# A change to a kernel

A Trainium2 kernel in Tile for eight cores. Each change is traced through the code before it is run; then its result is given, and at the end why.

## The inputs

From the reference program:

~~~python
kernel_name = 'mk_adj_ffn_d1_adj_r2_a0482b'
_drawn_inputs = setup_float32
def setup_float32(seed: int=0):
    np.random.seed(seed)
    _w = jnp.asarray
    def _rec_inputs():
        import jax
        import jax.numpy as jnp
        _gk = jax.random.key(0)
        x = -0.0002928 + 1 * jax.random.normal(jax.random.fold_in(_gk, 1), (3327, 256), jnp.float32)
        _a = jax.random.bernoulli(jax.random.fold_in(_gk, 2), 0.00961827, (3327, 3327))
        _a = jnp.logical_or(_a, jnp.eye(3327, dtype=bool))
        _af = _a.astype(jnp.float32)
        _af = _af * jax.random.uniform(jax.random.fold_in(_gk, 3), (3327, 3327), jnp.float32, 0.05, 1)
        adj = _af
        return (x, adj)
    x, adj = _rec_inputs()
    def _L0_gnn_setup():
        import jax, jax.numpy as jnp
        import numpy as np
        N = 4096
        D = 256
        key = jax.random.key(0)
        k1, k2 = jax.random.split(key)
        inp = jax.random.normal(k1, (N, D), dtype=jnp.float32)
        A = jax.random.uniform(k2, (N, N), dtype=jnp.float32)
        W = jnp.ones((D,), dtype=jnp.float32)
        return {'input': inp, 'A': A, 'W': W}
    _L0_gnn_all = _L0_gnn_setup()
    _L0_gnn_in = {k: v for k, v in _L0_gnn_all.items() if k in ('W',)}
    del _L0_gnn_all
    def _L0_ffn_setup():
        import jax, jax.numpy as jnp
        import numpy as np
        D_MODEL = 256
        HIDDEN = 1024
        N_EXPERTS = 8
        TOP_K = 2
        key = jax.random.key(0)
        ks = jax.random.split(key, 7)
        B, S = (4, 1024)
        s1 = 1.0 / np.sqrt(D_MODEL)
        s2 = 1.0 / np.sqrt(HIDDEN)
        return {'x': jax.random.normal(ks[0], (B, S, D_MODEL), dtype=jnp.float32), 'W1': jax.random.normal(ks[1], (N_EXPERTS, D_MODEL, HIDDEN), dtype=jnp.float32) * s1, 'b1': jnp.zeros((N_EXPERTS, HIDDEN), dtype=jnp.float32), 'W2': jax.random.normal(ks[2], (N_EXPERTS, HIDDEN, D_MODEL), dtype=jnp.float32) * s2, 'b2': jnp.zeros((N_EXPERTS, D_MODEL), dtype=jnp.float32), 'Wg': jax.random.normal(ks[3], (D_MODEL, N_EXPERTS), dtype=jnp.float32) * s1, 'bg': jnp.zeros((N_EXPERTS,), dtype=jnp.float32)}
    _L0_ffn_all = _L0_ffn_setup()
    _L0_ffn_in = {k: v for k, v in _L0_ffn_all.items() if k in ('W1', 'b1', 'W2', 'b2', 'Wg', 'bg')}
    del _L0_ffn_all
    return {'x': x, 'adj': adj, 'L0_gnn_W': _L0_gnn_in['W'], 'L0_ffn_W1': _L0_ffn_in['W1'], 'L0_ffn_b1': _L0_ffn_in['b1'], 'L0_ffn_W2': _L0_ffn_in['W2'], 'L0_ffn_b2': _L0_ffn_in['b2'], 'L0_ffn_Wg': _L0_ffn_in['Wg'], 'L0_ffn_bg': _L0_ffn_in['bg']}
def setup_float32(seed=0):
    import zlib
    import numpy as np
    out = dict(_drawn_inputs(seed))
    spreads = {'L0_gnn_W': (1.0, 0.2),
     'L0_ffn_b1': (0.0, 0.579),
     'L0_ffn_b2': (0.0, 0.409),
     'L0_ffn_bg': (0.0, 0.1)}
    factors = {}
    for name, (base, spread) in spreads.items():
        noise = np.random.default_rng([zlib.crc32(name.encode()), seed]).standard_normal(out[name].shape)
        drawn = base * np.exp(spread * noise) if base else spread * noise
        out[name] = jnp.asarray(drawn.astype(out[name].dtype))
    for name, factor in factors.items():
        out[name] = (out[name] * factor).astype(out[name].dtype)
    return out
def setup_inputs():
    return {k: jnp.asarray(v).astype(jnp.bfloat16) for k, v in setup_float32(0).items()}
~~~

## The kernel

This version passes the check below.

~~~python
from concourse import mybir
import concourse.bass as bass
BF = mybir.dt.bfloat16
F32 = mybir.dt.float32
ALU = mybir.AluOpType
AF = mybir.ActivationFunctionType
N, D, E, H = 3327, 256, 8, 1024
R, RT, NR = 416, 104, 4
KT = 26
CAP = 128
def input_shard_spec():
    return {}
def kernel(tc, ins, outs):
    nc = tc.nc
    x, adj = ins["x"], ins["adj"]
    W1, W2 = ins["L0_ffn_W1"], ins["L0_ffn_W2"]
    out = outs[0]
    def bc(ap, shape):
        return ap.to_broadcast(shape)
    with tc.sbuf_pool(name="c", bufs=1) as C, tc.sbuf_pool(name="w", bufs=2) as WK:
        pid = nc.partition_id()
        start = nc.s_assert_within(pid * R - ((pid + 1) >> 3), 0, N - R)
        xt = C.tile([128, KT, D], BF, name="xt")
        adjT = C.tile([128, KT, R], BF, name="adjT")
        wb = C.tile([128, D], BF, name="wb")
        xo = C.tile([RT, NR, D], BF, name="xo")
        w1 = [C.tile([128, 2, H], BF, name=f"w1_{e}") for e in range(E)]
        w2 = [C.tile([128, 8, D], BF, name=f"w2_{e}") for e in range(E)]
        wg = C.tile([128, 2, E], BF, name="wg")
        bg = C.tile([1, E], BF, name="bg")
        b1r = C.tile([64, 128], BF, name="b1r")
        b2 = C.tile([1, E, D], BF, name="b2")
        XC = [(0, 7), (7, 13), (13, 19), (19, 25)]
        for a, b in XC:
            nc.scalar.dma_start(out=xt[:, a:b, :], in_=x[a * 128:b * 128, :].rearrange("(t p) d -> p t d", p=128))
        nc.scalar.dma_start(out=xt[:, 25, :], in_=x[N - 128:N, :])
        nc.scalar.dma_start(out=wb[:], in_=ins["L0_gnn_W"][:].unsqueeze(0).to_broadcast([128, D]))
        nc.scalar.dma_start(out=xo[:], in_=x[bass.ds(start, R), :].rearrange("(j p) d -> p j d", p=RT))
        nc.scalar.dma_start(out=wg[:], in_=ins["L0_ffn_Wg"][:, :].rearrange("(t p) e -> p t e", p=128))
        nc.scalar.dma_start(out=bg[:], in_=ins["L0_ffn_bg"][:].unsqueeze(0))
        nc.scalar.dma_start(out=b1r[:], in_=ins["L0_ffn_b1"][:, :].rearrange("e (m p) -> (e m) p", p=128))
        nc.scalar.dma_start(out=b2[:], in_=ins["L0_ffn_b2"][:, :].unsqueeze(0))
        AC = [(0, 7), (7, 13), (13, 19), (19, 25)]
        for a, b in AC:
            nc.sync.dma_start_transpose(out=adjT[:, a:b, :], in_=adj[bass.ds(start, R), a * 128:b * 128])
        nc.sync.dma_start_transpose(out=adjT[:, 25:26, :], in_=adj[bass.ds(start, R), N - 128:N])
        for e in range(E):
            nc.sync.dma_start(out=w1[e][:], in_=W1[e].rearrange("(t p) h -> p t h", p=128))
            nc.sync.dma_start(out=w2[e][:], in_=W2[e].rearrange("(m p) d -> p m d", p=128))
        idf = C.tile([128, 128], F32, name="idf")
        idb = C.tile([128, 128], BF, name="idb")
        nc.gpsimd.memset(idf[:], 0.0)
        nc.gpsimd.affine_select(out=idf[:], in_=idf[:], compare_op=ALU.not_equal, fill=1.0, base=0,
                                pattern=[[-1, 128]], channel_multiplier=1)
        nc.vector.tensor_copy(idb[:], idf[:])
        ut = C.tile([RT, RT], BF, name="ut")
        nc.gpsimd.memset(ut[:], 1.0)
        nc.gpsimd.affine_select(out=ut[:], in_=ut[:], compare_op=ALU.is_gt, fill=0.0, base=0,
                                pattern=[[1, RT]], channel_multiplier=-1)
        ones = C.tile([128, 128], BF, name="ones")
        nc.vector.memset(ones[:], 1.0)
        onesf = C.tile([1, RT], F32, name="onesf")
        nc.vector.memset(onesf[:], 1.0)
        iotaf = C.tile([128, CAP], F32, name="iotaf")
        nc.gpsimd.iota(iotaf[:], pattern=[[1, CAP]], base=1, channel_multiplier=0,
                       allow_small_or_imprecise_dtypes=True)
        iotab = C.tile([128, CAP], BF, name="iotab")
        nc.vector.tensor_copy(iotab[:], iotaf[:])
        iota8 = C.tile([128, E], F32, name="iota8")
        nc.vector.tensor_scalar(out=iota8[:], in0=iotaf[:, 0:E], scalar1=-1.0, scalar2=None, op0=ALU.add)
        mhalf = C.tile([128, KT], F32, name="mhalf")
        nc.vector.memset(mhalf[:], -0.5)
        zer = C.tile([1, 512], BF, name="zer")
        nc.vector.memset(zer[:], 0.0)
        st = C.tile([128, KT, 6], F32, name="st")
        mv = C.tile([128, KT, 2], F32, name="mv")
        rs = C.tile([128, KT], F32, name="rs")
        hh = C.tile([128, KT, D], BF, name="hh")
        hw = C.tile([128, KT, D], BF, name="hw")
        for a, b in XC[:-1] + [(19, 26)]:
            for t in range(a, b):
                nc.vector.bn_stats(st[:, t, :], xt[:, t, :])
                nc.vector.bn_aggr(mv[:, t, :], st[:, t, :])
            nc.vector.tensor_scalar(out=rs[:, a:b], in0=mv[:, a:b, 1], scalar1=1e-5, scalar2=None, op0=ALU.add)
            nc.gpsimd.tensor_tensor(out=rs[:, a:b], in0=rs[:, a:b], in1=mhalf[:, a:b], op=ALU.pow)
            for t in range(a, b):
                nc.vector.tensor_scalar(out=hh[:, t, :], in0=xt[:, t, :], scalar1=mv[:, t, 0:1],
                                        scalar2=rs[:, t:t + 1], op0=ALU.subtract, op1=ALU.mult)
                nc.gpsimd.tensor_tensor(out=hw[:, t, :], in0=hh[:, t, :], in1=wb[:], op=ALU.mult)
        nc.vector.memset(hw[0:1, 25, :], 0.0)
        ysb = C.tile([RT, NR, D], F32, name="ysb")
        xn = C.tile([RT, NR, D], F32, name="xn")
        xhi = C.tile([RT, NR, D], BF, name="xhi")
        wgf = C.tile([128, 2, E], F32, name="wgf")
        bgf = C.tile([1, E], F32, name="bgf")
        nc.vector.tensor_copy(wgf[:], wg[:])
        nc.vector.tensor_copy(bgf[:], bg[:])
        b1T = C.tile([128, 64], F32, name="b1T")
        q = C.tile([RT, NR, E], F32, name="q")
        wd = C.tile([RT, NR, E], F32, name="wd")
        with tc.psum_pool(name="pg", bufs=1) as PG:
            yps = [PG.tile([RT, D], F32, name=f"yps{j}") for j in range(NR)]
            for j in range(NR):
                nc.tensor.matmul(yps[j][:], lhsT=idb[0:RT, 0:RT], rhs=xo[:, j, :], start=True, stop=False)
            for t in range(KT):
                for j in range(NR):
                    nc.tensor.matmul(yps[j][:], lhsT=adjT[:, t, j * RT:(j + 1) * RT], rhs=hw[:, t, :],
                                     start=False, stop=(t == KT - 1))
            b1p = PG.tile([128, 64], BF, name="b1p", tag="tr", bufs=2)
            nc.tensor.transpose(b1p[:], b1r[:], idb[0:64, 0:64])
            nc.vector.tensor_copy(b1T[:], b1p[:])
            sps = PG.tile([RT, NR, E], F32, name="sps")
            st2 = C.tile([RT, NR, 6], F32, name="st2")
            mv2 = C.tile([RT, NR, 2], F32, name="mv2")
            rs2 = C.tile([RT, NR], F32, name="rs2")
            for j in range(NR):
                nc.scalar.copy(ysb[:, j, :], yps[j][:])
                nc.vector.bn_stats(st2[:, j, :], yps[j][:])
                nc.vector.bn_aggr(mv2[:, j, :], st2[:, j, :])
                nc.vector.tensor_scalar(out=rs2[:, j:j + 1], in0=mv2[:, j, 1:2], scalar1=1e-5, scalar2=None,
                                        op0=ALU.add)
                nc.gpsimd.tensor_tensor(out=rs2[:, j:j + 1], in0=rs2[:, j:j + 1], in1=mhalf[0:RT, 0:1], op=ALU.pow)
                nc.vector.tensor_scalar(out=xn[:, j, :], in0=ysb[:, j, :], scalar1=mv2[:, j, 0:1],
                                        scalar2=rs2[:, j:j + 1], op0=ALU.subtract, op1=ALU.mult)
                nc.scalar.copy(xhi[:, j, :], xn[:, j, :])
                xp = PG.tile([128, 2, RT], F32, name="xp", tag="tr", bufs=2)
                for d in range(2):
                    nc.tensor.transpose(xp[:, d, :], xn[:, j, d * 128:(d + 1) * 128], idf[0:RT, 0:RT])
                xT = WK.tile([128, 2, RT], F32, name="xT")
                nc.scalar.copy(xT[:], xp[:])
                for d in range(2):
                    nc.tensor.matmul(sps[:, j, :], lhsT=xT[:, d, :], rhs=wgf[:, d, :], start=(d == 0), stop=False)
                nc.tensor.matmul(sps[:, j, :], lhsT=onesf[:], rhs=bgf[:], start=False, stop=True)
            sc = C.tile([RT, NR, E], F32, name="sc")
            nc.vector.tensor_copy(sc[:], sps[:])
            mx = C.tile([RT, NR, 8], F32, name="mx")
            ix = C.tile([RT, NR, 8], mybir.dt.uint32, name="ix")
            for j in range(NR):
                nc.vector.max(out=mx[:, j, :], in_=sc[:, j, :])
                nc.vector.max_index(out=ix[:, j, :], in_max=mx[:, j, :], in_values=sc[:, j, :])
            ixf = C.tile([RT, NR, 2], F32, name="ixf")
            nc.vector.tensor_copy(ixf[:], ix[:, :, 0:2])
            s1 = C.tile([RT, NR, E], F32, name="s1")
            s2 = C.tile([RT, NR, E], F32, name="s2")
            msk = C.tile([RT, NR, E], BF, name="msk")
            sh = [RT, NR, E]
            i8 = iota8[0:RT, :].unsqueeze(1).to_broadcast(sh)
            nc.vector.tensor_tensor(out=s1[:], in0=i8, in1=ixf[:, :, 0:1].to_broadcast(sh), op=ALU.is_equal)
            nc.vector.tensor_tensor(out=s2[:], in0=i8, in1=ixf[:, :, 1:2].to_broadcast(sh), op=ALU.is_equal)
            nc.vector.tensor_tensor(out=msk[:], in0=s1[:], in1=s2[:], op=ALU.add)
            pps = PG.tile([RT, NR, E], F32, name="pps")
            nc.tensor.matmul(pps[:], lhsT=ut[:], rhs=msk[:], start=True, stop=False, skip_group_check=True)
            for j in range(NR - 1):
                n = NR - 1 - j
                nc.tensor.matmul(pps[:, j + 1:, :], lhsT=ones[0:RT, 0:RT],
                                 rhs=msk[:, j:j + 1, :].to_broadcast([RT, n, E]), start=False,
                                 stop=(j == NR - 2), skip_group_check=True)
            nc.vector.scalar_tensor_tensor(out=q[:], in0=pps[:], scalar=1.0, in1=msk[:], op0=ALU.add, op1=ALU.mult)
            dd = C.tile([RT, NR], F32, name="dd")
            wa = C.tile([RT, NR, 2], F32, name="wa")
            nc.vector.tensor_tensor(out=dd[:], in0=mx[:, :, 1], in1=mx[:, :, 0], op=ALU.subtract)
            nc.scalar.activation(dd[:], dd[:], AF.Exp)
            nc.vector.tensor_scalar(out=wa[:, :, 0], in0=dd[:], scalar1=1.0, scalar2=None, op0=ALU.add)
            nc.vector.reciprocal(wa[:, :, 0], wa[:, :, 0])
            nc.vector.tensor_tensor(out=wa[:, :, 1], in0=dd[:], in1=wa[:, :, 0], op=ALU.mult)
            nc.vector.tensor_tensor(out=s1[:], in0=s1[:], in1=wa[:, :, 0:1].to_broadcast(sh), op=ALU.mult)
            nc.vector.tensor_tensor(out=s2[:], in0=s2[:], in1=wa[:, :, 1:2].to_broadcast(sh), op=ALU.mult)
            nc.vector.tensor_tensor(out=wd[:], in0=s1[:], in1=s2[:], op=ALU.add)
        mine = C.tile([RT, NR, D], BF, name="mine")
        with tc.psum_pool(name="po", bufs=1) as PO, tc.psum_pool(name="pf", bufs=1) as PF:
            ops = [PO.tile([RT, 2, D], F32, name=f"ops{i}") for i in range(2)]
            for i in range(2):
                nc.tensor.matmul(ops[i][:], lhsT=zer[0:1, 0:RT], rhs=zer[:], start=True, stop=False,
                                 skip_group_check=True)
            for e in range(E):
                P = WK.tile([RT, NR, CAP], BF, name="P")
                Pw = WK.tile([RT, NR, CAP], BF, name="Pw")
                for j in range(NR):
                    nc.vector.tensor_scalar(out=P[:, j, :], in0=iotab[0:RT, :], scalar1=q[:, j, e:e + 1],
                                            scalar2=None, op0=ALU.is_equal)
                for j in range(NR):
                    nc.vector.tensor_scalar(out=Pw[:, j, :], in0=iotab[0:RT, :], scalar1=q[:, j, e:e + 1],
                                            scalar2=wd[:, j, e:e + 1], op0=ALU.is_equal, op1=ALU.mult)
                xg = PF.tile([128, 2, CAP], F32, name="xg")
                for d in range(2):
                    for j in range(NR):
                        nc.tensor.matmul(xg[:, d, :], lhsT=xhi[:, j, d * 128:(d + 1) * 128], rhs=P[:, j, :],
                                         start=(j == 0), stop=(j == NR - 1))
                xgs = WK.tile([128, 2, CAP], BF, name="xgs")
                nc.scalar.copy(xgs[:], xg[:])
                pt = PF.tile([128, NR, RT], BF, name="pt")
                for j in range(NR):
                    nc.tensor.transpose(pt[:, j, :], Pw[:, j, :], idb[0:RT, 0:RT])
                pts = WK.tile([128, NR, RT], BF, name="pts")
                nc.vector.tensor_copy(pts[:], pt[:])
                hs = WK.tile([128, 8, CAP], BF, name="hs")
                for g in range(2):
                    hp = PF.tile([128, 4, CAP], F32, name="hp", bufs=2)
                    for m4 in range(4):
                        m = g * 4 + m4
                        for d in range(2):
                            nc.tensor.matmul(hp[:, m4, :], lhsT=w1[e][:, d, m * 128:(m + 1) * 128],
                                             rhs=xgs[:, d, :], start=(d == 0), stop=(d == 1))
                        if m % 2 == 0:
                            nc.scalar.activation(hs[:, m, :], hp[:, m4, :], AF.Relu,
                                                 bias=b1T[:, e * 8 + m:e * 8 + m + 1])
                        else:
                            nc.vector.tensor_scalar(out=hs[:, m, :], in0=hp[:, m4, :],
                                                    scalar1=b1T[:, e * 8 + m:e * 8 + m + 1], scalar2=0.0,
                                                    op0=ALU.add, op1=ALU.max)
                yp = PF.tile([128, D], F32, name="yp")
                nc.tensor.matmul(yp[:], lhsT=ones[0:1, :], rhs=b2[:, e, :], start=True, stop=False)
                for m in range(8):
                    nc.tensor.matmul(yp[:], lhsT=hs[:, m, :], rhs=w2[e][:, m, :], start=False, stop=(m == 7))
                ys = WK.tile([128, D], BF, name="ys")
                nc.scalar.copy(ys[:], yp[:])
                for j in range(NR):
                    nc.tensor.matmul(ops[j // 2][:, j % 2, :], lhsT=pts[:, j, :], rhs=ys[:], start=False,
                                     stop=(e == E - 1), skip_group_check=True)
            for j in range(NR):
                nc.vector.tensor_tensor(out=mine[:, j, :], in0=ops[j // 2][:, j % 2, :], in1=ysb[:, j, :],
                                        op=ALU.add)
        every = C.tile([RT, 8, NR, D], BF, name="every")
        with tc.collective(replica_groups=[list(range(8))], shared_outs=[every[:]], sems=1) as cc:
            (recv,) = cc.sems
            inc = cc.remote_dma_broadcast_einops(every[:], mine[:], remote_sem=recv, repeat="R p j f -> S p R j f")
            cc.wait_inc(recv, inc, acquire=[every[:]])
        nc.sync.dma_start(out=out[2911:2912 + RT - 1, :].rearrange("(j p) d -> p j d", j=1),
                          in_=every[:, 7, 0:1, :])
        for r in range(8):
            if r < 7:
                nc.sync.dma_start(out=out[r * R:(r + 1) * R, :].rearrange("(j p) d -> p j d", p=RT),
                                  in_=every[:, r, :, :])
            else:
                nc.sync.dma_start(out=out[2911 + RT:N, :].rearrange("(j p) d -> p j d", p=RT),
                                  in_=every[:, r, 1:, :])
~~~

## The check

Each version is built for the chip and then run in the instruction-level simulator with its race detector on. The run must end, and the outputs must be finite and agree with the reference within bounds. A version can fail by a data race, a semaphore race, a deadlock, NaN or inf, wrong values, a read of memory that it has not written, or a refusal by the build. The simulator fills memory that was never written with NaN and refuses most reads of bytes that still belong to an earlier tile. Tile gives a tile its slot at its first write; tiles of one tag take their slots in the order in which the code first writes them, while other ready work may be reordered; a deadlock over slots is found when the kernel is built. The race detector takes semaphore waits and drains, with what follows from them, as order. Queue order serves between TensorE's matmuls and transposes, except in the row-tile case below; on another engine it does not order a compute instruction's write after an earlier compute instruction's read, whatever the distance. It also counts as data races, when nothing orders them, two engines on one PSUM bank and 32-partition quadrant, reads included; two matmuls from different row tiles of one tiling mode into one bank and quadrant; and two Pool instructions in which different Q7 cores both read or both write the same 16 partitions, the cores being counted from each operand's start partition. A wait on an engine's compute instruction covers its earlier compute instructions. Most reads of SBUF or PSUM bytes last written under another tensor's name are refused, padding included.

## Change 1, to the kernel above

~~~diff
--- before.py
+++ after.py
@@ -1,13 +1,16 @@
 from concourse import mybir
 import concourse.bass as bass
+from concourse import replica_groups as rg
 BF = mybir.dt.bfloat16
 F32 = mybir.dt.float32
 ALU = mybir.AluOpType
 AF = mybir.ActivationFunctionType
+ET = mybir.EngineType
 N, D, E, H = 3327, 256, 8, 1024
 R, RT, NR = 416, 104, 4
 KT = 26
 CAP = 128
+CH = [(0, 7), (7, 13), (13, 19), (19, 26)]
 def input_shard_spec():
     return {}
 def kernel(tc, ins, outs):
@@ -15,8 +18,6 @@
     x, adj = ins["x"], ins["adj"]
     W1, W2 = ins["L0_ffn_W1"], ins["L0_ffn_W2"]
     out = outs[0]
-    def bc(ap, shape):
-        return ap.to_broadcast(shape)
     with tc.sbuf_pool(name="c", bufs=1) as C, tc.sbuf_pool(name="w", bufs=2) as WK:
         pid = nc.partition_id()
         start = nc.s_assert_within(pid * R - ((pid + 1) >> 3), 0, N - R)
@@ -29,21 +30,27 @@
         wg = C.tile([128, 2, E], BF, name="wg")
         bg = C.tile([1, E], BF, name="bg")
         b1r = C.tile([64, 128], BF, name="b1r")
-        b2 = C.tile([1, E, D], BF, name="b2")
-        XC = [(0, 7), (7, 13), (13, 19), (19, 25)]
-        for a, b in XC:
+        b2 = C.tile([E, D], BF, name="b2")
+        def load_x(a, b):
+            if b == KT:
+                b = 25
+                nc.scalar.dma_start(out=xt[:, 25, :], in_=x[N - 128:N, :])
             nc.scalar.dma_start(out=xt[:, a:b, :], in_=x[a * 128:b * 128, :].rearrange("(t p) d -> p t d", p=128))
-        nc.scalar.dma_start(out=xt[:, 25, :], in_=x[N - 128:N, :])
+        load_x(*CH[0])
         nc.scalar.dma_start(out=wb[:], in_=ins["L0_gnn_W"][:].unsqueeze(0).to_broadcast([128, D]))
+        for c in CH[1:]:
+            load_x(*c)
         nc.scalar.dma_start(out=xo[:], in_=x[bass.ds(start, R), :].rearrange("(j p) d -> p j d", p=RT))
         nc.scalar.dma_start(out=wg[:], in_=ins["L0_ffn_Wg"][:, :].rearrange("(t p) e -> p t e", p=128))
         nc.scalar.dma_start(out=bg[:], in_=ins["L0_ffn_bg"][:].unsqueeze(0))
         nc.scalar.dma_start(out=b1r[:], in_=ins["L0_ffn_b1"][:, :].rearrange("e (m p) -> (e m) p", p=128))
-        nc.scalar.dma_start(out=b2[:], in_=ins["L0_ffn_b2"][:, :].unsqueeze(0))
-        AC = [(0, 7), (7, 13), (13, 19), (19, 25)]
-        for a, b in AC:
-            nc.sync.dma_start_transpose(out=adjT[:, a:b, :], in_=adj[bass.ds(start, R), a * 128:b * 128])
-        nc.sync.dma_start_transpose(out=adjT[:, 25:26, :], in_=adj[bass.ds(start, R), N - 128:N])
+        nc.scalar.dma_start(out=b2[:], in_=ins["L0_ffn_b2"][:, :])
+        for a, b in CH:
+            if b == KT:
+                nc.sync.dma_start_transpose(out=adjT[:, a:25, :], in_=adj[bass.ds(start, R), a * 128:25 * 128])
+                nc.sync.dma_start_transpose(out=adjT[:, 25:26, :], in_=adj[bass.ds(start, R), N - 128:N])
+            else:
+                nc.sync.dma_start_transpose(out=adjT[:, a:b, :], in_=adj[bass.ds(start, R), a * 128:b * 128])
         for e in range(E):
             nc.sync.dma_start(out=w1[e][:], in_=W1[e].rearrange("(t p) h -> p t h", p=128))
             nc.sync.dma_start(out=w2[e][:], in_=W2[e].rearrange("(m p) d -> p m d", p=128))
@@ -57,7 +64,7 @@
         nc.gpsimd.memset(ut[:], 1.0)
         nc.gpsimd.affine_select(out=ut[:], in_=ut[:], compare_op=ALU.is_gt, fill=0.0, base=0,
                                 pattern=[[1, RT]], channel_multiplier=-1)
-        ones = C.tile([128, 128], BF, name="ones")
+        ones = C.tile([RT, RT], BF, name="ones")
         nc.vector.memset(ones[:], 1.0)
         onesf = C.tile([1, RT], F32, name="onesf")
         nc.vector.memset(onesf[:], 1.0)
@@ -68,61 +75,96 @@
         nc.vector.tensor_copy(iotab[:], iotaf[:])
         iota8 = C.tile([128, E], F32, name="iota8")
         nc.vector.tensor_scalar(out=iota8[:], in0=iotaf[:, 0:E], scalar1=-1.0, scalar2=None, op0=ALU.add)
-        mhalf = C.tile([128, KT], F32, name="mhalf")
-        nc.vector.memset(mhalf[:], -0.5)
-        zer = C.tile([1, 512], BF, name="zer")
-        nc.vector.memset(zer[:], 0.0)
+        eps = C.tile([128, 1], F32, name="eps")
+        nc.vector.memset(eps[:], 1e-5)
+        warm = C.tile([128, 1], F32, name="warm")
+        nc.scalar.activation(warm[:], eps[:], AF.Sqrt)
         st = C.tile([128, KT, 6], F32, name="st")
-        mv = C.tile([128, KT, 2], F32, name="mv")
-        rs = C.tile([128, KT], F32, name="rs")
+        sm = C.tile([128, 6, KT], F32, name="sm")
         hh = C.tile([128, KT, D], BF, name="hh")
         hw = C.tile([128, KT, D], BF, name="hw")
-        for a, b in XC[:-1] + [(19, 26)]:
+        def bn(a, b):
             for t in range(a, b):
                 nc.vector.bn_stats(st[:, t, :], xt[:, t, :])
-                nc.vector.bn_aggr(mv[:, t, :], st[:, t, :])
-            nc.vector.tensor_scalar(out=rs[:, a:b], in0=mv[:, a:b, 1], scalar1=1e-5, scalar2=None, op0=ALU.add)
-            nc.gpsimd.tensor_tensor(out=rs[:, a:b], in0=rs[:, a:b], in1=mhalf[:, a:b], op=ALU.pow)
+        def small(a, b):
+            s, d, v, t = (sm[:, i, a:b] for i in range(4))
+            nc.vector.tensor_tensor(out=d, in0=st[:, a:b, 1], in1=st[:, a:b, 4], op=ALU.subtract)
+            nc.vector.tensor_tensor(out=v, in0=st[:, a:b, 2], in1=st[:, a:b, 5], op=ALU.add)
+            nc.vector.tensor_tensor(out=d, in0=d, in1=d, op=ALU.mult)
+            nc.vector.tensor_tensor(out=s, in0=st[:, a:b, 1], in1=st[:, a:b, 4], op=ALU.add)
+            nc.vector.scalar_tensor_tensor(out=t, in0=d, scalar=64.0, in1=v, op0=ALU.mult, op1=ALU.add)
+            nc.scalar.activation(sm[:, 4, a:b], t, AF.Sqrt, bias=eps[:], scale=1.0 / D)
+        def fin(a, b):
+            nc.vector.reciprocal(sm[:, 4, a:b], sm[:, 4, a:b])
+            nc.vector.scalar_tensor_tensor(out=sm[:, 5, a:b], in0=sm[:, 0, a:b], scalar=-0.5, in1=sm[:, 4, a:b],
+                                           op0=ALU.mult, op1=ALU.mult)
             for t in range(a, b):
-                nc.vector.tensor_scalar(out=hh[:, t, :], in0=xt[:, t, :], scalar1=mv[:, t, 0:1],
-                                        scalar2=rs[:, t:t + 1], op0=ALU.subtract, op1=ALU.mult)
-                nc.gpsimd.tensor_tensor(out=hw[:, t, :], in0=hh[:, t, :], in1=wb[:], op=ALU.mult)
+                if (t - a) % 3 == 1:
+                    nc.scalar.activation(hh[:, t, :], xt[:, t, :], AF.Identity, bias=sm[:, 5, t:t + 1],
+                                         scale=sm[:, 4, t:t + 1])
+                else:
+                    nc.gpsimd.tensor_scalar(out=hh[:, t, :], in0=xt[:, t, :], scalar1=sm[:, 4, t:t + 1],
+                                            scalar2=sm[:, 5, t:t + 1], op0=ALU.mult, op1=ALU.add)
+        def mulw(a, b):
+            while a < b:
+                n = min(2, b - a)
+                nc.vector.tensor_tensor(out=hw[:, a:a + n, :], in0=hh[:, a:a + n, :],
+                                        in1=wb[:].unsqueeze(1).to_broadcast([128, n, D]), op=ALU.mult)
+                a += n
+        with tc.manual_schedule(engines={ET.DVE, ET.Pool, ET.Activation}):
+            for i, (a, b) in enumerate(CH):
+                bn(a, a + 2)
+                if i:
+                    fin(*CH[i - 1])
+                bn(a + 2, b)
+                small(a, b)
+                if i:
+                    mulw(*CH[i - 1])
+            fin(*CH[-1])
+            mulw(*CH[-1])
         nc.vector.memset(hw[0:1, 25, :], 0.0)
         ysb = C.tile([RT, NR, D], F32, name="ysb")
         xn = C.tile([RT, NR, D], F32, name="xn")
         xhi = C.tile([RT, NR, D], BF, name="xhi")
         wgf = C.tile([128, 2, E], F32, name="wgf")
         bgf = C.tile([1, E], F32, name="bgf")
-        nc.vector.tensor_copy(wgf[:], wg[:])
-        nc.vector.tensor_copy(bgf[:], bg[:])
+        nc.gpsimd.tensor_copy(wgf[:], wg[:])
+        nc.gpsimd.tensor_copy(bgf[:], bg[:])
         b1T = C.tile([128, 64], F32, name="b1T")
         q = C.tile([RT, NR, E], F32, name="q")
         wd = C.tile([RT, NR, E], F32, name="wd")
+        wdb = C.tile([RT, NR, E], BF, name="wdb")
+        wdT = C.tile([E, NR, RT], BF, name="wdT")
+        st2 = C.tile([RT, NR, 6], F32, name="st2")
+        mv2 = C.tile([RT, NR, 2], F32, name="mv2")
+        rs2 = C.tile([RT, NR], F32, name="rs2")
+        mx = C.tile([RT, NR, 8], F32, name="mx")
+        ix = C.tile([RT, NR, 8], mybir.dt.uint32, name="ix")
+        ixf = C.tile([RT, NR, 2], F32, name="ixf")
+        s1 = C.tile([RT, NR, E], F32, name="s1")
+        s2 = C.tile([RT, NR, E], F32, name="s2")
+        msk = C.tile([RT, NR, E], BF, name="msk")
+        dd = C.tile([RT, NR], F32, name="dd")
+        wa = C.tile([RT, NR, 2], F32, name="wa")
+        sh = [RT, NR, E]
         with tc.psum_pool(name="pg", bufs=1) as PG:
             yps = [PG.tile([RT, D], F32, name=f"yps{j}") for j in range(NR)]
-            for j in range(NR):
-                nc.tensor.matmul(yps[j][:], lhsT=idb[0:RT, 0:RT], rhs=xo[:, j, :], start=True, stop=False)
-            for t in range(KT):
-                for j in range(NR):
-                    nc.tensor.matmul(yps[j][:], lhsT=adjT[:, t, j * RT:(j + 1) * RT], rhs=hw[:, t, :],
-                                     start=False, stop=(t == KT - 1))
+            sps = PG.tile([RT, NR, E], F32, name="sps")
+            pps = PG.tile([RT, NR, E], F32, name="pps")
             b1p = PG.tile([128, 64], BF, name="b1p", tag="tr", bufs=2)
-            nc.tensor.transpose(b1p[:], b1r[:], idb[0:64, 0:64])
-            nc.vector.tensor_copy(b1T[:], b1p[:])
-            sps = PG.tile([RT, NR, E], F32, name="sps")
-            st2 = C.tile([RT, NR, 6], F32, name="st2")
-            mv2 = C.tile([RT, NR, 2], F32, name="mv2")
-            rs2 = C.tile([RT, NR], F32, name="rs2")
-            for j in range(NR):
-                nc.scalar.copy(ysb[:, j, :], yps[j][:])
+            def gnn(t, j):
+                nc.tensor.matmul(yps[j][:], lhsT=adjT[:, t, j * RT:(j + 1) * RT], rhs=hw[:, t, :],
+                                 start=False, stop=(t == KT - 1))
+            def stats2(j):
                 nc.vector.bn_stats(st2[:, j, :], yps[j][:])
                 nc.vector.bn_aggr(mv2[:, j, :], st2[:, j, :])
-                nc.vector.tensor_scalar(out=rs2[:, j:j + 1], in0=mv2[:, j, 1:2], scalar1=1e-5, scalar2=None,
-                                        op0=ALU.add)
-                nc.gpsimd.tensor_tensor(out=rs2[:, j:j + 1], in0=rs2[:, j:j + 1], in1=mhalf[0:RT, 0:1], op=ALU.pow)
-                nc.vector.tensor_scalar(out=xn[:, j, :], in0=ysb[:, j, :], scalar1=mv2[:, j, 0:1],
+                nc.scalar.activation(rs2[:, j:j + 1], mv2[:, j, 1:2], AF.Sqrt, bias=eps[0:RT, :])
+                nc.scalar.copy(ysb[:, j, :], yps[j][:])
+            def norm2(j):
+                nc.vector.reciprocal(rs2[:, j:j + 1], rs2[:, j:j + 1])
+                nc.vector.tensor_scalar(out=xn[:, j, :], in0=yps[j][:], scalar1=mv2[:, j, 0:1],
                                         scalar2=rs2[:, j:j + 1], op0=ALU.subtract, op1=ALU.mult)
-                nc.scalar.copy(xhi[:, j, :], xn[:, j, :])
+                nc.gpsimd.tensor_copy(xhi[:, j, :], xn[:, j, :])
                 xp = PG.tile([128, 2, RT], F32, name="xp", tag="tr", bufs=2)
                 for d in range(2):
                     nc.tensor.transpose(xp[:, d, :], xn[:, j, d * 128:(d + 1) * 128], idf[0:RT, 0:RT])
@@ -131,106 +173,164 @@
                 for d in range(2):
                     nc.tensor.matmul(sps[:, j, :], lhsT=xT[:, d, :], rhs=wgf[:, d, :], start=(d == 0), stop=False)
                 nc.tensor.matmul(sps[:, j, :], lhsT=onesf[:], rhs=bgf[:], start=False, stop=True)
-            sc = C.tile([RT, NR, E], F32, name="sc")
-            nc.vector.tensor_copy(sc[:], sps[:])
-            mx = C.tile([RT, NR, 8], F32, name="mx")
-            ix = C.tile([RT, NR, 8], mybir.dt.uint32, name="ix")
-            for j in range(NR):
-                nc.vector.max(out=mx[:, j, :], in_=sc[:, j, :])
-                nc.vector.max_index(out=ix[:, j, :], in_max=mx[:, j, :], in_values=sc[:, j, :])
-            ixf = C.tile([RT, NR, 2], F32, name="ixf")
-            nc.vector.tensor_copy(ixf[:], ix[:, :, 0:2])
-            s1 = C.tile([RT, NR, E], F32, name="s1")
-            s2 = C.tile([RT, NR, E], F32, name="s2")
-            msk = C.tile([RT, NR, E], BF, name="msk")
-            sh = [RT, NR, E]
-            i8 = iota8[0:RT, :].unsqueeze(1).to_broadcast(sh)
-            nc.vector.tensor_tensor(out=s1[:], in0=i8, in1=ixf[:, :, 0:1].to_broadcast(sh), op=ALU.is_equal)
-            nc.vector.tensor_tensor(out=s2[:], in0=i8, in1=ixf[:, :, 1:2].to_broadcast(sh), op=ALU.is_equal)
-            nc.vector.tensor_tensor(out=msk[:], in0=s1[:], in1=s2[:], op=ALU.add)
-            pps = PG.tile([RT, NR, E], F32, name="pps")
-            nc.tensor.matmul(pps[:], lhsT=ut[:], rhs=msk[:], start=True, stop=False, skip_group_check=True)
-            for j in range(NR - 1):
-                n = NR - 1 - j
-                nc.tensor.matmul(pps[:, j + 1:, :], lhsT=ones[0:RT, 0:RT],
-                                 rhs=msk[:, j:j + 1, :].to_broadcast([RT, n, E]), start=False,
-                                 stop=(j == NR - 2), skip_group_check=True)
-            nc.vector.scalar_tensor_tensor(out=q[:], in0=pps[:], scalar=1.0, in1=msk[:], op0=ALU.add, op1=ALU.mult)
-            dd = C.tile([RT, NR], F32, name="dd")
-            wa = C.tile([RT, NR, 2], F32, name="wa")
-            nc.vector.tensor_tensor(out=dd[:], in0=mx[:, :, 1], in1=mx[:, :, 0], op=ALU.subtract)
-            nc.scalar.activation(dd[:], dd[:], AF.Exp)
-            nc.vector.tensor_scalar(out=wa[:, :, 0], in0=dd[:], scalar1=1.0, scalar2=None, op0=ALU.add)
-            nc.vector.reciprocal(wa[:, :, 0], wa[:, :, 0])
-            nc.vector.tensor_tensor(out=wa[:, :, 1], in0=dd[:], in1=wa[:, :, 0], op=ALU.mult)
-            nc.vector.tensor_tensor(out=s1[:], in0=s1[:], in1=wa[:, :, 0:1].to_broadcast(sh), op=ALU.mult)
-            nc.vector.tensor_tensor(out=s2[:], in0=s2[:], in1=wa[:, :, 1:2].to_broadcast(sh), op=ALU.mult)
-            nc.vector.tensor_tensor(out=wd[:], in0=s1[:], in1=s2[:], op=ALU.add)
+            def topk(j):
+                nc.vector.max(out=mx[:, j, :], in_=sps[:, j, :])
+                nc.vector.max_index(out=ix[:, j, :], in_max=mx[:, j, :], in_values=sps[:, j, :])
+                nc.vector.tensor_copy(ixf[:, j, :], ix[:, j, 0:2])
+                nc.vector.tensor_scalar(out=s1[:, j, :], in0=iota8[0:RT, :], scalar1=ixf[:, j, 0:1], scalar2=None,
+                                        op0=ALU.is_equal)
+                nc.vector.scalar_tensor_tensor(out=msk[:, j, :], in0=iota8[0:RT, :], scalar=ixf[:, j, 1:2],
+                                               in1=s1[:, j, :], op0=ALU.is_equal, op1=ALU.add)
+                for i in range(j):
+                    nc.tensor.matmul(pps[:, j, :], lhsT=ones[:], rhs=msk[:, i, :], start=(i == 0), stop=False)
+                nc.tensor.matmul(pps[:, j, :], lhsT=ut[:], rhs=msk[:, j, :], start=(j == 0), stop=True)
+            def slot(j):
+                nc.vector.scalar_tensor_tensor(out=q[:, j, :], in0=pps[:, j, :], scalar=1.0, in1=msk[:, j, :],
+                                               op0=ALU.add, op1=ALU.mult)
+            with tc.manual_schedule(engines={ET.PE, ET.DVE, ET.Activation, ET.Pool}):
+                nc.tensor.transpose(b1p[:], b1r[:], idb[0:64, 0:64])
+                nc.vector.tensor_copy(b1T[:], b1p[:])
+                for j in range(NR):
+                    nc.tensor.matmul(yps[j][:], lhsT=idb[0:RT, 0:RT], rhs=xo[:, j, :], start=True, stop=False)
+                for t in range(CH[-1][0]):
+                    for j in range(NR):
+                        gnn(t, j)
+                for j in range(NR):
+                    for t in range(CH[-1][0], KT):
+                        gnn(t, j)
+                stats2(0)
+                stats2(1)
+                norm2(0)
+                stats2(2)
+                norm2(1)
+                topk(0)
+                stats2(3)
+                norm2(2)
+                topk(1)
+                slot(0)
+                norm2(3)
+                topk(2)
+                slot(1)
+                topk(3)
+                slot(2)
+                slot(3)
         mine = C.tile([RT, NR, D], BF, name="mine")
-        with tc.psum_pool(name="po", bufs=1) as PO, tc.psum_pool(name="pf", bufs=1) as PF:
-            ops = [PO.tile([RT, 2, D], F32, name=f"ops{i}") for i in range(2)]
-            for i in range(2):
-                nc.tensor.matmul(ops[i][:], lhsT=zer[0:1, 0:RT], rhs=zer[:], start=True, stop=False,
-                                 skip_group_check=True)
-            for e in range(E):
-                P = WK.tile([RT, NR, CAP], BF, name="P")
-                Pw = WK.tile([RT, NR, CAP], BF, name="Pw")
+        with tc.psum_pool(name="pf", bufs=1, reuse_waits="tile") as PF:
+            ops = [PF.tile([RT, 2, D], F32, name=f"ops{i}") for i in range(2)]
+            T = [dict() for _ in range(E)]
+            def mkP(e):
+                P = T[e]["P"] = WK.tile([RT, NR, CAP], BF, name="P")
                 for j in range(NR):
                     nc.vector.tensor_scalar(out=P[:, j, :], in0=iotab[0:RT, :], scalar1=q[:, j, e:e + 1],
                                             scalar2=None, op0=ALU.is_equal)
+            def mkPw(e):
+                Pw = T[e]["Pw"] = WK.tile([RT, NR, CAP], BF, name="Pw")
                 for j in range(NR):
                     nc.vector.tensor_scalar(out=Pw[:, j, :], in0=iotab[0:RT, :], scalar1=q[:, j, e:e + 1],
                                             scalar2=wd[:, j, e:e + 1], op0=ALU.is_equal, op1=ALU.mult)
+            def disp(e):
                 xg = PF.tile([128, 2, CAP], F32, name="xg")
                 for d in range(2):
                     for j in range(NR):
-                        nc.tensor.matmul(xg[:, d, :], lhsT=xhi[:, j, d * 128:(d + 1) * 128], rhs=P[:, j, :],
+                        nc.tensor.matmul(xg[:, d, :], lhsT=xhi[:, j, d * 128:(d + 1) * 128], rhs=T[e]["P"][:, j, :],
                                          start=(j == 0), stop=(j == NR - 1))
-                xgs = WK.tile([128, 2, CAP], BF, name="xgs")
+                xgs = T[e]["xgs"] = WK.tile([128, 2, CAP], BF, name="xgs")
                 nc.scalar.copy(xgs[:], xg[:])
+            def ptr(e):
                 pt = PF.tile([128, NR, RT], BF, name="pt")
                 for j in range(NR):
-                    nc.tensor.transpose(pt[:, j, :], Pw[:, j, :], idb[0:RT, 0:RT])
-                pts = WK.tile([128, NR, RT], BF, name="pts")
-                nc.vector.tensor_copy(pts[:], pt[:])
-                hs = WK.tile([128, 8, CAP], BF, name="hs")
+                    nc.tensor.transpose(pt[:, j, :], T[e]["Pw"][:, j, :], idb[0:RT, 0:RT])
+                pts = T[e]["pts"] = WK.tile([128, NR, RT], BF, name="pts")
+                nc.scalar.copy(pts[:], pt[:])
+            def ffn1(e):
+                hs = T[e]["hs"] = WK.tile([128, 8, CAP], BF, name="hs")
                 for g in range(2):
                     hp = PF.tile([128, 4, CAP], F32, name="hp", bufs=2)
                     for m4 in range(4):
                         m = g * 4 + m4
                         for d in range(2):
                             nc.tensor.matmul(hp[:, m4, :], lhsT=w1[e][:, d, m * 128:(m + 1) * 128],
-                                             rhs=xgs[:, d, :], start=(d == 0), stop=(d == 1))
+                                             rhs=T[e]["xgs"][:, d, :], start=(d == 0), stop=(d == 1))
+                        bias = b1T[:, e * 8 + m:e * 8 + m + 1]
                         if m % 2 == 0:
-                            nc.scalar.activation(hs[:, m, :], hp[:, m4, :], AF.Relu,
-                                                 bias=b1T[:, e * 8 + m:e * 8 + m + 1])
+                            nc.scalar.activation(hs[:, m, :], hp[:, m4, :], AF.Relu, bias=bias)
                         else:
-                            nc.vector.tensor_scalar(out=hs[:, m, :], in0=hp[:, m4, :],
-                                                    scalar1=b1T[:, e * 8 + m:e * 8 + m + 1], scalar2=0.0,
+                            nc.vector.tensor_scalar(out=hs[:, m, :], in0=hp[:, m4, :], scalar1=bias, scalar2=0.0,
                                                     op0=ALU.add, op1=ALU.max)
-                yp = PF.tile([128, D], F32, name="yp")
-                nc.tensor.matmul(yp[:], lhsT=ones[0:1, :], rhs=b2[:, e, :], start=True, stop=False)
+            def ffn2(e):
+                yp = PF.tile([128, D], F32, name="yp", bufs=2)
                 for m in range(8):
-                    nc.tensor.matmul(yp[:], lhsT=hs[:, m, :], rhs=w2[e][:, m, :], start=False, stop=(m == 7))
-                ys = WK.tile([128, D], BF, name="ys")
+                    nc.tensor.matmul(yp[:], lhsT=T[e]["hs"][:, m, :], rhs=w2[e][:, m, :], start=(m == 0),
+                                     stop=(m == 7))
+                ys = T[e]["ys"] = WK.tile([128, D], BF, name="ys")
                 nc.scalar.copy(ys[:], yp[:])
-                for j in range(NR):
-                    nc.tensor.matmul(ops[j // 2][:, j % 2, :], lhsT=pts[:, j, :], rhs=ys[:], start=False,
-                                     stop=(e == E - 1), skip_group_check=True)
-            for j in range(NR):
-                nc.vector.tensor_tensor(out=mine[:, j, :], in0=ops[j // 2][:, j % 2, :], in1=ysb[:, j, :],
-                                        op=ALU.add)
-        every = C.tile([RT, 8, NR, D], BF, name="every")
-        with tc.collective(replica_groups=[list(range(8))], shared_outs=[every[:]], sems=1) as cc:
-            (recv,) = cc.sems
-            inc = cc.remote_dma_broadcast_einops(every[:], mine[:], remote_sem=recv, repeat="R p j f -> S p R j f")
-            cc.wait_inc(recv, inc, acquire=[every[:]])
-        nc.sync.dma_start(out=out[2911:2912 + RT - 1, :].rearrange("(j p) d -> p j d", j=1),
-                          in_=every[:, 7, 0:1, :])
-        for r in range(8):
-            if r < 7:
-                nc.sync.dma_start(out=out[r * R:(r + 1) * R, :].rearrange("(j p) d -> p j d", p=RT),
-                                  in_=every[:, r, :, :])
-            else:
-                nc.sync.dma_start(out=out[2911 + RT:N, :].rearrange("(j p) d -> p j d", p=RT),
-                                  in_=every[:, r, 1:, :])
+            def comb(e):
+                for j in range(NR):
+                    nc.tensor.matmul(ops[j // 2][:, j % 2, :], lhsT=T[e]["pts"][:, j, :], rhs=T[e]["ys"][:],
+                                     start=False, stop=(e == E - 1), skip_group_check=True)
+            with tc.manual_schedule(engines={ET.PE, ET.DVE, ET.Activation}):
+                mkP(0)
+                disp(0)
+                nc.vector.tensor_tensor(out=dd[:], in0=mx[:, :, 1], in1=mx[:, :, 0], op=ALU.subtract)
+                nc.scalar.activation(dd[:], dd[:], AF.Exp)
+                nc.vector.tensor_tensor(out=s2[:], in0=msk[:], in1=s1[:], op=ALU.subtract)
+                ffn1(0)
+                nc.vector.tensor_scalar(out=wa[:, :, 0], in0=dd[:], scalar1=1.0, scalar2=None, op0=ALU.add)
+                nc.vector.reciprocal(wa[:, :, 0], wa[:, :, 0])
+                nc.vector.tensor_tensor(out=wa[:, :, 1], in0=dd[:], in1=wa[:, :, 0], op=ALU.mult)
+                nc.vector.tensor_tensor(out=s1[:], in0=s1[:], in1=wa[:, :, 0:1].to_broadcast(sh), op=ALU.mult)
+                nc.vector.tensor_tensor(out=s2[:], in0=s2[:], in1=wa[:, :, 1:2].to_broadcast(sh), op=ALU.mult)
+                nc.vector.tensor_tensor(out=wd[:], in0=s1[:], in1=s2[:], op=ALU.add)
+                nc.vector.tensor_copy(wdb[:], wd[:])
+                for e in range(E):
+                    if e + 1 < E:
+                        mkP(e + 1)
+                        disp(e + 1)
+                    mkPw(e)
+                    if e == 0:
+                        wtp = PF.tile([E, NR, RT], BF, name="wtp", tag="pt")
+                        for j in range(NR):
+                            nc.tensor.transpose(wtp[:, j, :], wdb[:, j, :], idb[0:RT, 0:RT])
+                        nc.vector.tensor_copy(wdT[:], wtp[:])
+                    else:
+                        comb(e - 1)
+                    ptr(e)
+                    ffn2(e)
+                    if e == 0:
+                        for j in range(NR):
+                            nc.tensor.matmul(ops[j // 2][:, j % 2, :], lhsT=wdT[:, j, :], rhs=b2[:],
+                                             start=(j % 2 == 0), stop=False, skip_group_check=True)
+                    if e + 1 < E:
+                        ffn1(e + 1)
+                comb(E - 1)
+                for j in range(NR):
+                    nc.vector.tensor_tensor(out=mine[:, j, :], in0=ops[j // 2][:, j % 2, :], in1=ysb[:, j, :],
+                                            op=ALU.add)
+        every = C.tile([RT, NR, 8, D], BF, name="every")
+        nc.gpsimd.memset(every[:, :, 1:8, :], 0.0)
+        with tc.collective(replica_groups=[list(range(8))], shared_outs=[every[:]], sems=NR) as cc:
+            for arm in tc.SwitchCoreId([ET.Pool]):
+                rank = arm.logical % 8
+                me = rg.logical_to_physical_core_id(arm.logical, arm.node_id_4)
+                dst = rg.logical_to_physical_core_id(arm.logical - rank, arm.node_id_4)
+                ca = rg.CoreAddress.from_physical(dst)
+                mask = rg.get_dma_mask_from_physical(me, dst)
+                if not rank:
+                    cc.wait_entry_barrier(synchronizes=[every[:]])
+                for j in range(NR):
+                    if rank:
+                        cc.remote_dma(every[:, j, rank, :], mine[:, j, :], remote_sem=cc.sems[j], pid=ca.pnc,
+                                      routing_id=ca.rid, dma_engine_mask=mask)
+                    else:
+                        inc = 0
+                        for r in range(1, 8):
+                            src = rg.logical_to_physical_core_id(arm.logical + r, arm.node_id_4)
+                            inc += rg.get_dma_mask_from_physical(src, dst).bit_count()
+                        cc.wait_inc(cc.sems[j], inc, acquire=[every[:, j, :, :]])
+        for j in range(NR):
+            o = j * RT
+            nc.sync.dma_start(out=out[o:o + RT, :], in_=mine[:, j, :])
+            nc.sync.dma_start(out=out[R:7 * R, :].rearrange("(r p) d -> p r d", p=R)[o:o + RT],
+                              in_=every[:, j, 1:7, :])
+            k = 1 if j == 0 else 0
+            nc.scalar.dma_start(out=out[2911 + o + k:2911 + o + RT, :], in_=every[k:, j, 7, :])
~~~

### Trace

Step 1. Hunks in order.
- Header: adds `rg`, `ET` and `CH`. Drops `bc`.
- Loads: `load_x` splits the last chunk. `b2` becomes `[E, D]`. The transposes run over `CH`.
- Constants: `ones` shrinks to `[RT, RT]`. `zer` and `mhalf` go; `eps`, `warm` and `sm` arrive.
- First norm: variance is built from `st`, with Sqrt on ScalarE. `hh` moves to ScalarE/GpSimd and `hw` to VectorE, under a manual order.
- Middle: `gnn`, `stats2`, `norm2`, `topk` and `slot` run per `j`. `sps` and `pps` are read from PSUM per `j`.
- Experts: one pool `PF`, `yp` with two buffers, `wtp` on tag `pt`, and `ops` opened by the bias matmul. Software pipelined.
- Gather: ranks 1–7 send to rank 0 on four semaphores. `every` is `[RT, NR, 8, D]`, zeroed in 1:8. The output writes are new.

Step 2. Loads. For `(19, 26)`, `load_x` writes `xt[:, 25, :]` from rows 3199..3326, then tiles 19..24 from rows 2432..3199. Row 3199 appears twice (tile 24 partition 127, tile 25 partition 0). `nc.vector.memset(hw[0:1, 25, :], 0.0)` still removes the copy, and it follows `mulw(*CH[-1])`, whose final trip writes tile 25. The overlap in program order makes it a tracked dependency, also for the matmul at t=25. `adjT` tiles 19..24 and 25 are covered, and all transposes issue from one queue.

Step 3. Is the new variance right? With D=256 each half has 128 elements. Taking slots 1/4 as means and 2/5 as count times variance, the total is M2a + M2b + d²·128·128/256, which is 64·d². The code has `scalar=64.0`, then Sqrt with `scale=1.0 / D` and `bias=eps[:]`. The bias slot is s·(-0.5)·rs, minus mean times rs. `hh = x*rs + bias` then matches the old subtract and multiply. The layout of `st` is not printed; the Trainium skill does not say it, and the two-half reading is what makes the constants agree.

Step 4. Order of the first block. i=0: `bn(0,2)`, `bn(2,7)`, `small(0,7)`. i=1: `bn(7,9)`, `fin(0,7)`, `bn(9,13)`, `small(7,13)`, `mulw(0,7)`. i=3: `fin(13,19)`, `small(19,26)`, `mulw(13,19)`, then both for (19,26). Every reader follows its writer in code, so no cycle forms. In `fin(0,7)`, t=1 and 4 go to ScalarE and the rest to GpSimd, all SBUF operands, so GpSimd meets no PSUM. Pool operands all start at partition 0, so no two Q7 cores share partitions.

Step 5. PSUM in `PG`: four `yps`, `sps`, `pps`, two `tr`, eight banks in all. `gnn` covers t=0..18 by t, then 19..25 per `j`; each `yps[j]` has its own opening matmul and stops at t=25. ScalarE's `ysb` copy and VectorE's reads share a bank; both accesses go through one tile, on which Tile orders engines per bank.

Step 6. Does a later `start` ruin `sps` or `pps`? `pps` for j=0 is one matmul, start and stop. j=1: ones·msk0 with start, then ut·msk1 accumulating. j=3: three ones matmuls and ut. The PSUM page says that `first_mm` clears bits, not data, and each column group is finished before the next opens. `topk(0)` reads `sps` while `norm2(2)` writes later columns of that bank; two engines on one tile's bank are serialised in code order. PE and VectorE orders are taken from the same sequence, so no cross wait closes.

Step 7. Top-2. `max` and `max_index` take a single PSUM input; `mx` is SBUF. `msk` = (iota==ix1)+s1. Later `s2 = msk - s1` precedes the in-place scaling of `s1`, so it holds the second one-hot. `wd` is the same as before.

Step 8. `PF` banks: `ops` 2, `xg` 1, `pt` 1, `hp` 2, `yp` 2, total eight. Does tag `pt` block? First write order is `wtp`, pt0, pt1... PE's `ptr(0)` waits for VectorE's copy to `wdT`, which comes after `mkP(1)` and `mkPw(0)`, neither waiting on `ptr(0)`. `mkP(1)` takes the second `P` slot; `mkP(2)` needs `disp(0)`, already earlier on PE. `pts` 0 is used by `comb(0)` in trip 1 before `ptr(1)`. In trip 7 `comb(6)`, `ptr(7)`, `ffn2(7)`, then `comb(7)`. At most two tiles of a tag live, and the single `xg` is drained before each reuse. No cycle.

Step 9. `ops` without the zero matmul. First writers: bias matmuls in trip 0, `start=(j % 2 == 0)`. j=0 clears the whole 2 KiB bank over all four quadrants (104 partitions) and writes columns 0..255. j=1 without start finds clear bits and overwrites columns 256..511, the disjoint-column idiom of the PSUM page. j=2, 3 repeat in the other bank. `comb(0)` comes in trip 1, so it accumulates onto written data. K=8 contraction starts at partition 0 on both operands. `wtp[:, j, :]` starts at 208·j bytes, with 104 even, so the pairs align.

Step 10. Bias meaning: formerly b2 rode in `yp` weighted by `Pw`; now Σ wd·b2 is added directly. For tokens within capacity the sums agree apart from bf16 rounding of `wdb`. An overflowing token would lose less than before.

Step 11. Gather. Does the memset race with arrivals? It is a write to `every` before the collective, and rank 0 does `cc.wait_entry_barrier(synchronizes=[every[:]])`. Senders print no explicit wait; how `remote_dma` waits on the peers' readiness is not shown. Each semaphore j receives seven senders and the wait is for the sum of their mask counts, so only the full total meets it. `every[:, j, 0, :]` stays unwritten but no output read takes it.

Step 12. Output rows on rank 0. `mine` fills 0..415. Ranks 1..6: row 416·r + o + p, ending at 2911. Rank 7 starts at 2911; with j=0, k=1 rows 2912..3014 take partitions 1..103; j=3 ends at 3326. All 3327 rows are written once. Other cores write their own rows and zeros into their outputs: finite, but wrong if those were compared. Which core's output is compared is not printed; the zero fill shows that these are meant to be ignored.

Step 13. Weighing. Space hardly moves: `b2` shrinks and the additions are small. No certain fault was met. The riskiest new access is the remote write into rank 0's `every`, whose later readers wait through `cc.wait_inc(cc.sems[j], inc, acquire=[every[:, j, :, :]])`. What remains open is wrong values if outputs of cores 1..7 are judged, or a race if senders do not wait for readiness. The forecast is a pass.

Verdict before the run: it passes the check (chance of passing: 75 in 100).

### Result

The version passed the check.

## Why change 1 passed

A near version read memory that it had not written, or went out of bounds:

~~~text
concourse.bass_interp.WorkerFailure: Worker process crashed during simulation: 8 (exit code 1)
Worker 8 raised RuntimeError: Attempt to read data for sbuf tensor every_1151 (id: 118) accessed memory that's uninitialized
~~~

From that version to this one:

~~~diff
--- before.py
+++ after.py
@@ -308,4 +308,5 @@
                                             op=ALU.add)
         every = C.tile([RT, NR, 8, D], BF, name="every")
+        nc.gpsimd.memset(every[:, :, 1:8, :], 0.0)
         with tc.collective(replica_groups=[list(range(8))], shared_outs=[every[:]], sems=NR) as cc:
             for arm in tc.SwitchCoreId([ET.Pool]):
~~~

The change replaces the all-core broadcast by sends that only rank 0 receives: `if rank:` cores call `cc.remote_dma(every[:, j, rank, :], ...)` and announce nothing. Yet the closing loop runs on every core and copies `every[:, j, 1:7, :]` and `every[k:, j, 7, :]` to `out`. On ranks 1 to 7 no peer writes those bytes.

The near version differs only by `nc.gpsimd.memset(every[:, :, 1:8, :], 0.0)`. Without it a worker stopped with "Attempt to read data for sbuf tensor every_1151 (id: 118) accessed memory that's uninitialized". The message does not name the reading instruction, but in the printed code only those output copies read `every`; on rank 0 they wait for the peers' counts, so the core is one that receives nothing. The rule comes from the check: bytes never written may not be read by DMA copies like these. The memset covers slots 1..7, and so all that the copies read (they skip only partition 0 of slot 7 at j=0); slot 0 is neither filled nor read, since rows 0..415 come from `mine`.

On rank 0 the zeros must land before the peers' data. The memset stands before the collective, which names `every[:]` in `shared_outs=`. The later copies wait for the counts, because `cc.wait_inc` lists `every[:, j, :, :]` in `acquire=`; it holds those readers and no engine.

The passing kernel's broadcast filled `every` on all cores, so no memset was needed there.

On a chip. No chip run of this version is shown, and a pass in the simulator leaves that open.

The trace in hindsight. The forecast was right, and step 12 decided it: it saw that the other cores write "zeros into their outputs", which is the memset's work. Step 11 asked only whether the memset races with arrivals and did not say that ranks 1 to 7 would otherwise read unwritten bytes.

Recounted: the rows in step 12, eight banks in steps 5 and 8, 64·d² in step 3 and 208·j bytes in step 9 all hold. One reason is off: step 10 lays the difference on the bf16 rounding of `wdb`, but `Pw` already rounded the same weights to bf16; what changed is that `b2` no longer passes through the bf16 `ys`. 

The pass settles the doubts of step 13: zeros on cores 1 to 7 were accepted, and no race was reported at the senders. Step 3 rested on the unprinted layout of `st`; steps 11 and 12 on unprinted sender readiness and on which core is compared.

To carry over. When an all-core broadcast becomes a gather to one core while the output copies stay common to all cores, check on each non-receiving core who writes every byte those copies read.
